# A change to a kernel

A Trainium2 kernel in raw Bass for eight cores. Each change is traced through the code before it is run; then its result is given, and at the end why.

## The inputs

The reference program's inputs, by name, type and shape, before any split over the cores:

~~~text
L0_attn_x: float32 [8, 2048, 1024]
L0_attn_time_decay: float32 [1024]
L0_attn_time_first: float32 [1024]
L0_attn_time_mix_k: float32 [1, 1, 1024]
L0_attn_time_mix_v: float32 [1, 1, 1024]
L0_attn_time_mix_r: float32 [1, 1, 1024]
L0_attn_W_k: float32 [1024, 1024]
L0_attn_W_v: float32 [1024, 1024]
L0_attn_W_r: float32 [1024, 1024]
L0_attn_W_o: float32 [1024, 1024]
L0_ffn_wqkv: float32 [2, 1024, 1536]
L0_ffn_q_scale: float32 [2, 64]
L0_ffn_k_scale: float32 [2, 64]
L0_ffn_wo: float32 [2, 512, 1024]
L0_ffn_ln_g: float32 [2, 1024]
L0_ffn_ln_b: float32 [2, 1024]
L0_ffn_w1: float32 [2, 1024, 5460]
L0_ffn_b1: float32 [2, 5460]
L0_ffn_w2: float32 [2, 2730, 1024]
L0_ffn_b2: float32 [2, 1024]
~~~

## The kernel

This version passes the check below. Parts that the changes do not touch are left out, as marked.

~~~python
import math
import numpy as np
from contextlib import ExitStack
import concourse.bass as bass
import concourse.mybir as mybir
from concourse.bass_utils import run_bass_kernel_spmd
F32 = mybir.dt.float32
BF16 = mybir.dt.bfloat16
AF = mybir.ActivationFunctionType
ALU = mybir.AluOpType
AX = mybir.AxisListType
T = 2048
D = 1024
# ... lines 14 to 22 left out
FT = 512
NF = T // FT
NT = T // 128
NPS = 4 * NF
# ... lines 27 to 73 left out
        self.sem = sem
# ... lines 75 to 77 left out
    def tick(self, *name):
        self.n += 1
        if name:
            self.table[name] = self.n
        return 1
    def at(self, *name):
        return self.table.get(name, 1) if self.dry else self.table[name]
# ... lines 85 to 91 left out
def build(nc):
    dt = lambda nm, shp, k=None: (nc.dram_tensor(nm, shp, F32, kind=k)
                                  if k else nc.dram_tensor(nm, shp, F32)).ap()
    x_h = dt("x", [T, D], "ExternalInput")
    out_h = dt("out", [T, D], "ExternalOutput")
# ... lines 97 to 101 left out
    qks_h = dt("qks", [2, 256], "ExternalInput")
    wkT_h = dt("wkT", [D, D], "ExternalInput")
    wvT_h = dt("wvT", [D, D], "ExternalInput")
    wrT_h = dt("wrT", [D, D], "ExternalInput")
    woT_h = dt("woT", [D, D], "ExternalInput")
    wqkv_h = dt("wqkv", [2, D, 1536], "ExternalInput")
    wof_h = dt("wof", [2, INNER, D], "ExternalInput")
    w1i_h = dt("w1i", [2, D, NSLOT * 128], "ExternalInput")
    w2p_h = dt("w2p", [2, NJ * 128, D], "ExternalInput")
    x1_h = nc.dram_tensor("x1", [T, D], BF16).ap()
    ya_h = dt("ya", [T + 1, D])
    yb_h = dt("yb", [T + 1, D])
    b2r_h = dt("b2r", [2, D], "ExternalInput")
    es = ExitStack()
    with es:
        sem = lambda nm: es.enter_context(nc.semaphore(nm))
        pe_done, dve_done, act_done, pool_done = (
            Done(sem("pe_done")), Done(sem("dve_done")),
            Done(sem("act_done")), Done(sem("pool_done")))
        ENGINES = (pe_done, dve_done, act_done, pool_done)
        smw_in, cbf_in, zero_out = sem("smw_in"), sem("cbf_in"), sem("zero_out")
        wk_in, wv_in, wr_in = ([sem(f"{nm}{h}_in") for h in range(2)]
                               for nm in ("wk", "wv", "wr"))
# ... lines 125 to 127 left out
        x1_out = [sem(f"x1_{k}_out") for k in range(2)]
        y0_out = [sem(f"y0_{k}_out") for k in range(2)]
# ... lines 130 to 140 left out
        yf_out = [[sem(f"yf{l}{k}_out") for k in range(3)] for l in range(2)]
# ... lines 142 to 146 left out
        def cbf(nm, r0=0, r1=128):
            o, w = cbf_off[nm]
            return CBF[r0:r1, o:o + w]
        def smw(nm):
            o, w = SMALL_OFF[nm]
            return SMW[:, o:o + w]
        front = ExitStack()
        fsb = lambda nm, shp, dty: front.enter_context(
            nc.sbuf_tensor(nm, shp, dty))
        WK = fsb("WK", [128, CH, D], BF16)
        WV = fsb("WV", [128, CH, D], BF16)
        WR = fsb("WR", [128, CH, D], BF16)
        WO = fsb("WO", [128, CH, D], BF16)
        XA = fsb("XA", [128, 2, D], F32)
        XB = fsb("XB", [128, 2, D], F32)
        HT = fsb("HT", [128, 2, D], BF16)
        H = fsb("H", [128, 2, CH, FT + 2], BF16)
        DX = fsb("DX", [128, CH, FT], BF16)
        XK = fsb("XK", [128, CH, FT], BF16)
        XV = fsb("XV", [128, CH, FT], BF16)
        XR = fsb("XR", [128, CH, FT], BF16)
        WKVR = fsb("WKVR", [128, 2, CH, FT], BF16)
        PP = fsb("PP", [128, 2, FT + 1], F32)
        DD = fsb("DD", [128, 2, FT], F32)
        E1 = fsb("E1", [128, 2, FT], F32)
        DP = fsb("DP", [128, 2, FT], F32)
        E2 = fsb("E2", [128, 2, FT], BF16)
        SG = fsb("SG", [128, 2, 2, FT], BF16)
        RG = fsb("RG", [128, 2, 2, FT], BF16)
        VT = fsb("VT", [128, 2, 2, FT], BF16)
        BB = fsb("BB", [128, 2, FT + 2], BF16)
        AA = fsb("AA", [128, 2, FT + 2], BF16)
        UN = fsb("UN", [128, 2, FT], BF16)
        QD = fsb("QD", [128, 2, FT], F32)
        RQ = fsb("RQ", [128, 2, FT], BF16)
        Z = fsb("Z", [128, 2, D], F32)
        X1T = fsb("X1T", [128, 2, D], BF16)
        CPP = fsb("CPP", [128, CH], F32)
        CBB = fsb("CBB", [128, CH], BF16)
        CAA = fsb("CAA", [128, CH], BF16)
        NU = fsb("NU", [128, CH], F32)
# ... lines 188 to 196 stand in the diff
        front.close()
        class Attn:
            def __init__(self, l):
# ... lines 200 to 204 left out
                self.WOF = asb("WOF", [128, 4, D], BF16)
# ... lines 206 to 216 left out
                self.YT = asb("YT", [128, 4, D], BF16)
                self.HQ = asb("HQ", [128, 2, CH, 128], BF16)
                self.RT = asb("RT", [128, 2, 4, 256], F32)
                self.QKS = asb("QKS", [128, 256], F32)
# ... lines 221 to 226 left out
                self.YR = asb("YR", [128, 3, D], F32)
# ... lines 228 to 241 left out
            def wo(self, half):
                return self.bank(3 + half)
# ... lines 244 to 249 left out
        class Ffn:
            def __init__(self, l):
# ... lines 252 to 260 left out
                self.ZN = bsb("ZN", [128, 4, D], BF16)
                self.YL = bsb("YL", [128, 2, D], F32)
                self.YS = bsb("YS", [128, 3, D], F32)
                self.B2 = bsb("B2B", [128, D], F32)
                self.GE = bsb("GE", [128, 2, FT], BF16)
                self.X1 = bsb("X1T", [128, 2, D], BF16)
# ... lines 267 to 275 left out
        A, F = [], []
        for l in range(2):
            A.append(Attn(l))
            F.append(Ffn(l))
# ... lines 280 to 285 stand in the diff
            return 5 * ps + j + 5
        def rot_r(ps, j):
            return 5 * ps + 2 + j + 5
# ... lines 289 to 291 left out
        for ps_ in range(NPS):
            for j_ in range(2):
                ROT[rot_v(ps_, j_)] = ("vt", ps_, j_)
                ROT[rot_r(ps_, j_)] = ("rg", ps_, j_)
# ... lines 296 to 316 left out
            i.then_inc(pe_done.sem, pe_done.tick(*name))
        def out_pe(pe, g):
            bb, tc = g // 4, g % 4
# ... lines 320 to 330 stand in the diff
                i.then_inc(pe_done.sem, pe_done.tick("o", g, half))
        def rwkv_pe(pe):
            pe.wait_ge(cbf_in, 16)
            for t in range(5):
                tr_pe(pe, t)
            for ps in range(NPS + 5):
                b, p = ps // 4, ps % 4
                if ps < NPS:
                    if p == 0:
                        pe.wait_ge(dve_done.sem, dve_done.at("mix", 0, b))
                    if b == 0 and p % 2 == 0:
                        pe.wait_ge(wk_in[p // 2], 16)
                    if ps >= 2:
                        pe.wait_ge(dve_done.sem, dve_done.at("dd", ps - 2))
                    for j in range(2):
                        gemm_pe(pe, kpair(ps, j), WK, XK, 2 * p + j, "k", ps, j)
                    if p == 0:
                        pe.wait_ge(dve_done.sem, dve_done.at("mix", 1, b))
# ... lines 349 to 353 left out
                    if p == 0:
                        pe.wait_ge(dve_done.sem, dve_done.at("mix", 2, b))
# ... lines 356 to 373 left out
        def hq_pe(pe, l, n):
            R = A[l]
# ... lines 376 to 383 left out
        def qkv_pe(pe, l, n, w):
            R = A[l]
            if w == 0:
# ... lines 387 to 390 left out
                elif n > 2:
# ... lines 392 to 403 left out
        def score_pe(pe, l, n, hp):
            R = A[l]
# ... lines 406 to 415 left out
            elif hp == 1:
                pe.wait_ge(act_done.sem, act_done.at("ex", l, n, 0, 1))
                if n:
                    pe.wait_ge(dve_done.sem, dve_done.at("on", l, n - 1))
                    qk_tr(pe, R.spare(1), R.OTK[:, (n - 1) % 2, :])
            elif hp == 2:
# ... lines 422 to 454 left out
        def ptr_pe(pe, l, n, hp, h):
            R = A[l]
# ... lines 457 to 461 left out
            elif u:
# ... lines 463 to 468 left out
        def pv_pe(pe, l, n, hp):
            R = A[l]
# ... lines 471 to 473 left out
                    pe.wait_ge(dve_done.sem, dve_done.at("on", l, n - 1))
# ... lines 475 to 488 left out
        def wo_pe(pe, l, n, half):
            R = A[l]
            if half == 0:
# ... lines 492 to 497 left out
            for kc in range(4):
                i = pe.matmul(R.wo(half), R.OF[:, n % 2, kc, :],
                              R.WOF[:, kc, half * 512:half * 512 + 512],
                              start=(kc == 0), stop=(kc == 3))
            i.then_inc(pe_done.sem, pe_done.tick("wo", l, n, half))
# ... lines 503 to 508 stand in the diff
                for w in range(3):
                    qkv_pe(pe, l, n, w)
            pe.wait_ge(pool_done.sem, pool_done.at("qb", l, 0))
# ... lines 512 to 549 left out
            pe.wait_ge(dve_done.sem, dve_done.at("on", l, NT - 1))
# ... lines 551 to 554 left out
        def zt_pe(pe, l, fb, p):
            R = F[l]
            pe.wait_ge(dve_done.sem, dve_done.at("zn", l, fb, 2 * p + 1))
            for half in range(2):
                if fb or p:
                    pe.wait_ge(dve_done.sem,
                               dve_done.at("hb", l, fb if p else fb - 1, 1 - p, half))
                for tt in range(2):
                    for cc in range(4):
                        c = half * 4 + cc
                        i = pe.transpose(
                            R.TP[half][:, cc * 256 + tt * 128:cc * 256 + tt * 128 + 128],
                            R.ZN[:, 2 * p + tt, c * 128:c * 128 + 128], cbf("ident"))
                i.then_inc(pe_done.sem, pe_done.tick("zt", l, fb, p, half))
        def ffn_pe(pe, l):
# ... lines 570 to 572 left out
            for fb in range(NF):
# ... lines 574 to 593 left out
                for tc in range(4):
                    for half in range(2):
                        first = tc == 0 and half == 0
# ... lines 597 to 600 left out
                        elif fb or tc:
                            pe.wait_ge(dve_done.sem,
                                       dve_done.at("ys", l, fb, tc - 1, half) if tc
                                       else dve_done.at("ys", l, fb - 1, 3, 1))
                        for j in range(NJ):
                            if first and j >= NJ - 2:
                                pe.wait_ge(dve_done.sem, dve_done.at("hact", l, fb, j))
                            i = pe.matmul(R.BY[half][:],
                                          R.HACT[:, j, tc * 128:tc * 128 + 128],
                                          R.W2P[:, j, half * 512:half * 512 + 512],
                                          start=(j == 0), stop=(j == NJ - 1))
                        i.then_inc(pe_done.sem, pe_done.tick("w2", l, fb, tc, half))
                    if tc < 2 and fb + 1 < NF:
                        zt_pe(pe, l, fb + 1, tc)
        def stats_v(v, BS, MV, srcs, *name):
            for h in range(2):
                if dve_done.n:
                    v.wait_ge(dve_done.sem, dve_done.n)
                v.bn_stats(BS[:, 6 * h:6 * h + 6], srcs[h]
                           ).then_inc(dve_done.sem, dve_done.tick())
            v.wait_ge(dve_done.sem, dve_done.n)
            v.bn_aggr(MV, BS[:]).then_inc(dve_done.sem, dve_done.tick(*name))
        def ln1_v(v, t):
# ... lines 624 to 636 stand in the diff
            v.wait_ge(act_done.sem, act_done.at("r2", g))
            if g >= 2:
                v.wait_ge(act_done.sem, act_done.at("y0", g - 2))
                v.wait_ge(y0_out[g % 2], 16 * (g // 2))
            else:
# ... lines 642 to 652 stand in the diff
                v.wait_ge(pool_done.sem, pool_done.at("hc", b))
                v.wait_ge(act_done.sem, act_done.at("sc", 2, b - 1))
            for q in range(2):
                cs = slice(4 * q, 4 * q + 4)
                v.tensor_tensor(DX[:, cs, :], H[:, b % 2, cs, 2:FT + 2],
                                H[:, b % 2, cs, 1:FT + 1], ALU.subtract
                                ).then_inc(dve_done.sem, dve_done.tick("dx", b, q))
        def mix_v(v, m, b):
            X = (XK, XV, XR)[m]
            v.wait_ge(act_done.sem, act_done.at("sc", m, b))
            for q in range(2):
                cs = slice(4 * q, 4 * q + 4)
                v.tensor_tensor(X[:, cs, :], X[:, cs, :], H[:, b % 2, cs, 2:FT + 2],
                                ALU.add
                                ).then_inc(dve_done.sem, dve_done.tick("mix", m, b))
        def decay_v(v, ps):
            p = ps % 4
            for j in range(2):
                oc = 2 * p + j
                v.wait_ge(pe_done.sem, pe_done.at("k", ps, j))
                if ps and j == 0:
                    v.wait_ge(pool_done.sem, pool_done.at("po", ps - 1))
                    v.wait_ge(dve_done.sem, dve_done.at("dd", ps - 1))
                v.tensor_tensor_scan(PP[:, j, 1:FT + 1],
                                     smw("w")[:, oc:oc + 1].to_broadcast([128, FT]),
# ... lines 678 to 684 left out
            v.tensor_tensor(DD[:], PP[:, :, 0:FT],
                            PK[:, o:o + 1024].rearrange("p (j n) -> p j n", j=2),
                            ALU.subtract).then_inc(dve_done.sem, dve_done.tick("dd", ps))
            v.wait_ge(dve_done.sem, dve_done.at("dd", ps))
# ... lines 689 to 691 left out
            for j in range(2):
                oc = 2 * p + j
                v.tensor_scalar(E1[:, j, :], DD[:, j, :], smw("w")[:, oc:oc + 1], 0.0,
                                ALU.add, ALU.min
                                ).then_inc(dve_done.sem, dve_done.tick("d1", ps, j))
            for j in range(2):
                oc = 2 * p + j
                v.tensor_scalar(DP[:, j, :], DD[:, j, :], smw("w")[:, oc:oc + 1], 0.0,
                                ALU.add, ALU.max
                                ).then_inc(dve_done.sem, dve_done.tick("d2", ps, j))
        def wkv_v(v, ps):
            b, p, k = ps // 4, ps % 4, ps % 2
            v.wait_ge(act_done.sem, act_done.at("rq", ps))
            v.wait_ge(dve_done.sem, dve_done.at("nm", ps))
            v.tensor_tensor(UN[:], UN[:], RQ[:], ALU.mult
                            ).then_inc(dve_done.sem, dve_done.tick("nq", ps))
            v.wait_ge(dve_done.sem, dve_done.at("nq", ps))
            v.wait_ge(act_done.sem, act_done.at("rg", ps, 1))
            if b >= 2:
                v.wait_ge(pe_done.sem, pe_done.at("o", 4 * (b - 2) + 3, 1))
            v.tensor_tensor(WKVR[:, b % 2, 2 * p:2 * p + 2, :], UN[:], RG[:, k], ALU.mult
                            ).then_inc(dve_done.sem, dve_done.tick("wk", ps))
        def state_v(v, ps):
# ... lines 715 to 719 left out
            for j in range(2):
                oc = 2 * p + j
                v.tensor_tensor_scan(BB[:, j, 2:FT + 2], E1[:, j, :], E2[:, j, :],
                                     CBB[:, oc:oc + 1], ALU.mult, ALU.add
                                     ).then_inc(dve_done.sem, dve_done.tick("bb", ps, j))
            v.wait_ge(act_done.sem, act_done.at("vt", ps, 1))
            if ps:
                v.wait_ge(dve_done.sem, dve_done.at("wk", ps - 1))
            v.tensor_tensor(UN[:], E2[:], VT[:, k], ALU.mult
# ... lines 729 to 732 left out
            if ps:
                v.wait_ge(act_done.sem, act_done.at("rq", ps - 1))
            v.scalar_tensor_tensor(QD[:], BB[:, :, 1:FT + 1], 1.0, SG[:, k],
                                   ALU.subtract, ALU.mult
                                   ).then_inc(dve_done.sem, dve_done.tick("qd", ps))
            v.wait_ge(dve_done.sem, dve_done.at("un", ps))
            for j in range(2):
                oc = 2 * p + j
                v.tensor_tensor_scan(AA[:, j, 2:FT + 2], E1[:, j, :], UN[:, j, :],
                                     CAA[:, oc:oc + 1], ALU.mult, ALU.add
# ... lines 743 to 745 left out
            v.tensor_tensor(UN[:], AA[:, :, 1:FT + 1], VT[:, k], ALU.subtract
                            ).then_inc(dve_done.sem, dve_done.tick("av", ps))
            v.wait_ge(dve_done.sem, dve_done.at("av", ps))
            v.tensor_tensor(UN[:], UN[:], SG[:, k], ALU.mult
# ... lines 750 to 753 left out
        def rwkv_v(v):
            v.wait_ge(smw_in, 16)
            v.tensor_scalar(NU[:], smw("u"), -1.0, None, ALU.mult
                            ).then_inc(dve_done.sem, dve_done.tick("nu"))
            for m, nm in enumerate(("tmk", "tmv", "tmr")):
                v.tensor_scalar(TM[:, m, :], smw(nm), 1.0, None, ALU.subtract
# ... lines 760 to 766 left out
            for ps in range(NPS + 6):
                p = ps % 4
                g = ps - 6
                if ps < NPS:
# ... lines 771 to 773 left out
                if 1 <= ps <= NPS:
# ... lines 775 to 777 left out
                last = p == 3 and ps + 1 < NPS
# ... lines 779 to 782 left out
                if ps < NPS:
# ... lines 784 to 790 left out
        def hq_v(v, l, n):
            R = A[l]
# ... lines 793 to 798 left out
        def rope_v(v, l, n, w):
            R = A[l]
# ... lines 801 to 813 left out
            v.tensor_tensor(t1, qk, rt[:, 0, w].unsqueeze(1).to_broadcast([128, 8, 64]),
                            ALU.mult).then_inc(dve_done.sem, dve_done.tick())
            v.tensor_tensor(t2[:, :, 0:32], qk[:, :, 32:64],
                            rt[:, 1, w, 0:32].unsqueeze(1).to_broadcast([128, 8, 32]),
                            ALU.mult).then_inc(dve_done.sem, dve_done.tick())
            v.tensor_tensor(t2[:, :, 32:64], qk[:, :, 0:32],
                            rt[:, 1, w, 32:64].unsqueeze(1).to_broadcast([128, 8, 32]),
                            ALU.mult).then_inc(dve_done.sem, dve_done.tick("t2", l, n, w))
        def ss_v(v, l, n):
            R = A[l]
# ... lines 824 to 831 left out
        def kb_v(v, l, n):
# ... lines 833 to 838 left out
            v.tensor_tensor(R.QKB[:, n % 2, 512:1024].rearrange("p (h d) -> p h d", h=8),
                            R.T1[:, n % 2, 512:1024].rearrange("p (h d) -> p h d", h=8),
                            R.RN[:, n % 4, 8:16].unsqueeze(2).to_broadcast([128, 8, 64]),
                            ALU.mult
                            ).then_inc(dve_done.sem, dve_done.tick("kb", l, n))
        def max_v(v, l, n, hp):
            R = A[l]
# ... lines 846 to 856 left out
            v.tensor_tensor(R.NB[:, u % 2, :], R.MX[:, u % 2, :],
                            R.RN[:, n % 4, 2 * hp:2 * hp + 2], ALU.mult
                            ).then_inc(dve_done.sem, dve_done.tick("nb", l, n, hp))
        def pt_v(v, l, n, hp):
            R = A[l]
# ... lines 862 to 868 left out
        def on_v(v, l, n):
            R = A[l]
            v.wait_ge(act_done.sem, act_done.at("ex", l, n, 3, 1))
            if n >= 2:
                v.wait_ge(dve_done.sem, dve_done.at("on", l, n - 2))
# ... lines 874 to 877 left out
            v.tensor_tensor(R.OTK[:, n % 2, :].rearrange("p (h d) -> p h d", h=8),
                            R.o().rearrange("p (h d) -> p h d", h=8),
                            R.RC[:, n % 2, :].unsqueeze(2).to_broadcast([128, 8, 64]),
                            ALU.mult
                            ).then_inc(dve_done.sem, dve_done.tick("on", l, n))
        def ya_v(v, l, n, half):
            R = A[l]
            if half == 0:
                v.wait_ge(yr_in[l][n % 3], 16 * (n // 3 + 1))
            v.wait_ge(pe_done.sem, pe_done.at("wo", l, n, half))
            yr = R.YR[:, n % 3, half * 512:half * 512 + 512]
            v.tensor_tensor(yr, yr, R.wo(half), ALU.add
                            ).then_inc(dve_done.sem, dve_done.tick("ya", l, n, half))
# ... lines 891 to 943 left out
        def zn_v(v, l, fb, p):
# ... lines 945 to 948 left out
            for k in range(2):
                v.wait_ge(dve_done.sem, dve_done.n)
                v.tensor_scalar(R.ZN[:, 2 * p + k, :], R.YL[:, k, :],
                                R.MV[:, k, 0:1], R.MV[:, k, 2:3],
                                ALU.subtract, ALU.mult
                                ).then_inc(dve_done.sem,
                                           dve_done.tick("zn", l, fb, 2 * p + k))
        def hb_v(v, l, fb, p):
            R = F[l]
            for half in range(2):
                v.wait_ge(pe_done.sem, pe_done.at("zt", l, fb, p, half))
                for cc in range(4):
                    c = half * 4 + cc
                    v.wait_ge(dve_done.sem, dve_done.n)
                    v.tensor_scalar(R.HB[:, c, p * 256:p * 256 + 256],
                                    R.TP[half][:, cc * 256:cc * 256 + 256],
                                    smw(f"lng{l}")[:, c:c + 1],
                                    smw(f"lnb{l}")[:, c:c + 1], ALU.mult, ALU.add
                                    ).then_inc(dve_done.sem,
                                               dve_done.tick("hb", l, fb, p, half))
        def ffn_v(v, l):
# ... lines 970 to 975 left out
            for fb in range(NF):
                for j in range(NJ):
# ... lines 978 to 981 left out
                    v.scalar_tensor_tensor(R.HACT[:, j, :], R.BA[jp][:],
                                           smw(f"b1i{l}")[:, 2 * j:2 * j + 1],
                                           R.GE[:, jp, :], ALU.add, ALU.mult
                                           ).then_inc(dve_done.sem,
                                                      dve_done.tick("hact", l, fb, j))
                    if fb + 1 < NF and j in (7, 15):
                        zs_v(v, l, fb + 1, j // 8)
                    if fb + 1 < NF and j in (9, 17):
                        zn_v(v, l, fb + 1, j // 8 - 1)
                for tc in range(4):
                    n = 4 * fb + tc
                    for half in range(2):
                        v.wait_ge(pe_done.sem, pe_done.at("w2", l, fb, tc, half))
                        v.wait_ge(pool_done.sem, pool_done.at("yb2", l, n))
                        v.wait_ge(dve_done.sem, dve_done.n)
                        ys = R.YS[:, n % 3, half * 512:half * 512 + 512]
                        v.tensor_tensor(ys, ys, R.BY[half][:], ALU.add
                                        ).then_inc(dve_done.sem,
                                                   dve_done.tick("ys", l, fb, tc, half))
                    if l == 1:
                        lnstat_v(v, R, R.YS[:, n % 3, :], 2 + n % 2, "fv", n)
                    if tc < 2 and fb + 1 < NF:
                        hb_v(v, l, fb + 1, tc)
                    if l == 1:
                        v.wait_ge(act_done.sem, act_done.at("fr", n))
                        v.wait_ge(dve_done.sem, dve_done.n)
                        v.tensor_scalar(R.YS[:, n % 3, :], R.YS[:, n % 3, :],
                                        R.MV[:, 2 + n % 2, 0:1],
                                        R.MV[:, 2 + n % 2, 2:3],
                                        ALU.subtract, ALU.mult
                                        ).then_inc(dve_done.sem,
                                                   dve_done.tick("fn", n))
        def rstd1_s(s, MV, ready, *name):
            s.wait_ge(dve_done.sem, ready)
            s.activation(MV[:, 2:3], MV[:, 1:2], AF.Ln, bias=smw("eps")
                         ).then_inc(act_done.sem, act_done.tick())
            s.wait_ge(act_done.sem, act_done.n)
# ... lines 1019 to 1030 stand in the diff
            s.wait_ge(pe_done.sem, pe_done.at("tr", t))
            if b >= 2 and tc == 0:
                s.wait_ge(dve_done.sem, dve_done.at("mix", 2, b - 2))
# ... lines 1034 to 1037 left out
        def sc_s(s, m, b):
# ... lines 1039 to 1041 left out
            for c in range(CH):
                s.wait_ge(dve_done.sem, dve_done.at("dx", b, c // 4))
                s.activation(X[:, c, :], DX[:, c, :], AF.Copy, scale=TM[:, m, c:c + 1]
                             ).then_inc(act_done.sem, act_done.tick("sc", m, b))
        def vr_s(s, ps):
# ... lines 1047 to 1053 left out
            if ps >= 2:
                s.wait_ge(dve_done.sem, dve_done.at("wk", ps - 2))
            for j in range(2):
                s.wait_ge(pe_done.sem, pe_done.at("r", ps, j))
                s.activation(RG[:, k, j, :], rot(rot_r(ps, j)), AF.Sigmoid
                             ).then_inc(act_done.sem, act_done.tick("rg", ps, j))
        def sg_s(s, ps):
            p, k = ps % 4, ps % 2
            s.wait_ge(dve_done.sem, dve_done.at("dd", ps))
            for j in range(2):
                oc = 2 * p + j
                s.activation(SG[:, k, j, :], DD[:, j, :], AF.Sigmoid,
                             bias=NU[:, oc:oc + 1]
                             ).then_inc(act_done.sem, act_done.tick("sg", ps, j))
        def e_s(s, ps):
            s.wait_ge(dve_done.sem, dve_done.at("d1", ps, 1))
            s.activation(E1[:], E1[:], AF.Exp
# ... lines 1071 to 1074 left out
            s.activation(E2[:], DP[:], AF.Exp, scale=-1.0
                         ).then_inc(act_done.sem, act_done.tick("e2", ps))
        def rq_s(s, ps):
            s.wait_ge(dve_done.sem, dve_done.at("qd", ps))
            s.activation(QD[:], QD[:], AF.Ln, bias=smw("one9")
                         ).then_inc(act_done.sem, act_done.tick("lq", ps))
            s.wait_ge(act_done.sem, act_done.at("lq", ps))
            if ps:
                s.wait_ge(dve_done.sem, dve_done.at("nq", ps - 1))
# ... lines 1084 to 1091 stand in the diff
                         bias=MV2[:, g % 2, 3:4]
                         ).then_inc(act_done.sem, act_done.tick("x1", g))
            s.wait_ge(pool_done.sem, pool_done.at("n3", g))
            s.wait_ge(act_done.sem, act_done.at("x1", g))
            s.activation(Z[:, g % 2, :], Z[:, g % 2, :], AF.Identity,
                         bias=MV3[:, g % 2, 3:4], scale=MV3[:, g % 2, 2:3]
                         ).then_inc(act_done.sem, act_done.tick("y0", g))
        def rwkv_s(s):
# ... lines 1100 to 1107 left out
            for ps in range(NPS + 6):
                p = ps % 4
                g = ps - 6
                last = p == 3 and ps + 1 < NPS
                if ps < NPS:
                    vr_s(s, ps)
                    sg_s(s, ps)
                if 0 <= g < NT:
                    rstd1_s(s, MV2[:, g % 2, :], dve_done.at("m2", g), "r2", g)
                if ps < NPS:
# ... lines 1118 to 1126 left out
                if ps < NPS:
# ... lines 1128 to 1133 left out
        def sq_s(s, l, n, w):
            R = A[l]
# ... lines 1136 to 1138 left out
            elif n:
                s.wait_ge(dve_done.sem, dve_done.at("sr", l, n - 1))
            s.activation(R.SQ[:, 512 * w:512 * w + 512], R.qkv(n, w), AF.Square
                         ).then_inc(act_done.sem, act_done.tick("sq", l, n, w))
        def vr_s2(s, l, n):
            R = A[l]
# ... lines 1145 to 1147 left out
        def rn_s(s, l, n):
            R = A[l]
# ... lines 1150 to 1152 left out
            s.activation(R.RN[:, n % 4, :], R.SS[:, n % 2, :], AF.Ln
                         ).then_inc(act_done.sem, act_done.tick("ln", l, n))
            s.wait_ge(act_done.sem, act_done.at("ln", l, n))
            s.activation(R.RN[:, n % 4, :], R.RN[:, n % 4, :], AF.Exp, scale=-0.5
                         ).then_inc(act_done.sem, act_done.tick("rn", l, n))
        def qz_s(s, l, n):
            R = A[l]
# ... lines 1160 to 1170 left out
        def kr_s(s, l, n):
            R = A[l]
# ... lines 1173 to 1181 left out
        def ex_s(s, l, n, hp, h):
            R = A[l]
# ... lines 1184 to 1192 left out
            s.activation(R.PRB[:, u % 2, h, 0:nk], S[:, 640 * h:640 * h + nk],
                         AF.Exp, bias=R.NB[:, u % 2, h:h + 1],
                         scale=R.RN[:, n % 4, 2 * hp + h:2 * hp + h + 1],
                         accum_out=R.SM[:, n % 2, 2 * hp + h:2 * hp + h + 1]
                         ).then_inc(act_done.sem, act_done.tick("ex", l, n, hp, h))
        def pt_s(s, l, n, hp):
            R = A[l]
# ... lines 1200 to 1206 left out
        def of_s(s, l, n):
            R = A[l]
# ... lines 1209 to 1252 left out
        def rstd_s(s, R, k, w, ready, *name):
            s.wait_ge(dve_done.sem, ready)
            s.wait_ge(act_done.sem, act_done.n)
            s.activation(R.MV[:, k:k + w, 2:3], R.MV[:, k:k + w, 1:2], AF.Ln,
                         bias=smw("eps")).then_inc(act_done.sem, act_done.tick())
            s.wait_ge(act_done.sem, act_done.n)
            s.activation(R.MV[:, k:k + w, 2:3], R.MV[:, k:k + w, 2:3], AF.Exp,
                         scale=-0.5).then_inc(act_done.sem, act_done.tick(*name))
        def ffn_s(s, l):
# ... lines 1262 to 1264 left out
            for fb in range(NF):
                for j in range(NJ):
# ... lines 1267 to 1273 left out
                    s.activation(R.GE[:, jp, :], R.BG[jp][:], AF.Gelu,
                                 bias=smw(f"b1i{l}")[:, 2 * j + 1:2 * j + 2]
                                 ).then_inc(act_done.sem,
                                            act_done.tick("gelu", l, fb, j))
                    if fb + 1 < NF and j in (7, 15):
# ... lines 1279 to 1282 left out
                    n = 4 * fb + tc
                    rstd_s(s, R, 2 + n % 2, 1, dve_done.at("fv", n), "fr", n)
        def negmean_g(g, MV, ready, *name):
# ... lines 1286 to 1295 stand in the diff
            if ps:
                g.wait_ge(dve_done.sem, dve_done.at("dd", ps - 1))
            g.tensor_copy(PP[:, :, 0:1], CPP[:, cs].unsqueeze(2)
# ... lines 1299 to 1301 left out
            g.tensor_copy(CPP[:, cs].unsqueeze(2), PP[:, :, FT:FT + 1]
                          ).then_inc(pool_done.sem, pool_done.tick("po", ps))
# ... lines 1304 to 1318 left out
        def front_g(g):
# ... lines 1320 to 1328 left out
            g.memset(Z[0:1, 1, :], 0.0).then_inc(pool_done.sem, pool_done.tick("zrow"))
# ... lines 1330 to 1337 left out
            for ps in range(NPS + 6):
                q = ps - 6
                if ps < NPS:
# ... lines 1341 to 1346 stand in the diff
                    if b >= 2:
                        g.wait_ge(dve_done.sem, dve_done.at("dx", b - 2, 1))
                    g.tensor_copy(H[:, b % 2, :, 1:2], H[:, 1 - b % 2, :, FT + 1:FT + 2]
                                  ).then_inc(pool_done.sem, pool_done.tick("hc", b))
# ... lines 1351 to 1359 stand in the diff
                if uses > 0:
                    e.wait_ge(sems[k], 16 * uses)
        def wof_g(g, l):
            g.dma_start(out=A[l].WOF[:], in_=wof_h[l].rearrange("(kc p) o -> p kc o", p=128)
                        ).then_inc(wa_in[l], 16)
        def wa_g(g, l):
            g.dma_start(out=A[l].WQKV[:], in_=wqkv_h[l].rearrange("(c p) o -> p c o", p=128)
                        ).then_inc(wa_in[l], 16)
            if l == 0:
                wof_g(g, 0)
# ... lines 1370 to 1375 stand in the diff
                        ).then_inc(yt_in[l][n % 4], 16)
            g.dma_start(out=R.YT[:, n % 4, 512:1024], in_=ya_h[r0:r0 + 128, 512:1024]
                        ).then_inc(yt_in[l][n % 4], 16)
        def rt_g(g, l, fb):
            R = A[l]
# ... lines 1381 to 1384 left out
            g.tensor_tensor(rt, rt, R.QKS[:].unsqueeze(1).to_broadcast([128, 4, 256]),
                            ALU.mult
                            ).then_inc(pool_done.sem, pool_done.tick("rt", l, fb))
        def qkb_g(g, l, n):
            R = A[l]
# ... lines 1390 to 1396 left out
            g.wait_ge(dve_done.sem, dve_done.at("t2", l, n, 1))
            g.tensor_tensor(R.T1[:, p, 512:1024], R.T1[:, p, 512:1024],
                            R.T2[:, p, 512:1024], ALU.add
# ... lines 1400 to 1416 stand in the diff
                g.wait_ge(pool_done.sem, pool_done.at("qz", l, h))
            rt_g(g, l, 0)
            qkb_g(g, l, 0)
            qkb_g(g, l, 1)
            for n in range(4, 7):
                yt_g(g, l, n)
            for n in range(NT):
# ... lines 1424 to 1427 left out
                if n + 7 < NT:
                    yt_g(g, l, n + 7)
# ... lines 1430 to 1452 left out
        def ffn_g(g, l):
# ... lines 1454 to 1463 left out
            for n in range(4 * NF):
                if l == 0 and n == 4 * NF - 4:
                    g.wait_ge(pe_done.sem, pe_done.at("w1a", 0, NF - 1, NJ - 1))
                    wa_g(g, 1)
                if l == 1 and n:
                    fo_g(g, n - 1)
                if n + 2 < 4 * NF:
                    yb2_g(g, l, n + 2)
            if l == 1:
                fo_g(g, 4 * NF - 1)
# ... lines 1474 to 1483 left out
        def front_y(y):
# ... lines 1485 to 1488 left out
            y.dma_start(out=ya_h[0:1, :], in_=Z[0:1, 1, :]).then_inc(zero_out, 16)
            y.dma_start(out=yb_h[0:1, :], in_=Z[0:1, 1, :]).then_inc(zero_out, 16)
            xb_y(y, 0)
            xb_y(y, 1)
            for ps in range(NPS + 6):
# ... lines 1494 to 1496 left out
                if 0 <= g < NT:
                    if g + 2 < NT:
                        xb_y(y, g + 2)
                    y.wait_ge(act_done.sem, act_done.at("x1", g))
                    y.dma_start(out=x1_h[g * 128:g * 128 + 128, :], in_=X1T[:, g % 2, :]
                                ).then_inc(x1_out[g % 2], 16)
# ... lines 1503 to 1509 stand in the diff
                        in_=ya_h[1 + n * 128:1 + n * 128 + 128, :]
                        ).then_inc(yr_in[l][n % 3], 16)
        def rt_y(y, l, fb):
            if fb >= 2:
                y.wait_ge(dve_done.sem, dve_done.at("t2", l, 4 * fb - 5, 1))
            y.dma_start(out=A[l].RT[:, fb % 2, :, :],
# ... lines 1516 to 1533 stand in the diff
                if n % 4 == 3 and n // 4 + 2 < NF:
                    rt_y(y, l, n // 4 + 2)
                y.wait_ge(dve_done.sem, dve_done.at("ya", l, n, 1))
                y.dma_start(out=yb_h[1 + n * 128:1 + n * 128 + 128, :],
                            in_=R.YR[:, n % 3, :]
                            ).then_inc(ya_out[l][n % 3], 16)
                if n + 3 < NT:
                    yr_y(y, l, n + 3)
# ... lines 1542 to 1555 left out
        def ys_y(y, l, n):
            R = F[l]
            if n >= 3:
                y.wait_ge(yf_out[l][n % 3], 16 * (n // 3))
# ... lines 1560 to 1566 left out
        def ffn_y(y, l):
            R = F[l]
            y.wait_ge(pe_done.sem, pe_done.at("wo", l, NT - 1, 1))
            wait_stores(y, ya_out[l], 4 * NF)
            y.dma_start(out=R.B2[:], in_=b2r_h[l:l + 1, :].to_broadcast([128, D])
# ... lines 1572 to 1575 left out
            for fb in range(NF):
                if fb + 1 < NF:
                    yl_y(y, l, fb + 1)
                for tc in range(4):
                    n = 4 * fb + tc
                    if n + 2 < 4 * NF:
                        ys_y(y, l, n + 2)
                    if l == 0:
                        y.wait_ge(dve_done.sem, dve_done.at("ys", l, fb, tc, 1))
                        y.dma_start(out=ya_h[1 + n * 128:1 + n * 128 + 128, :],
                                    in_=R.YS[:, n % 3, :]
                                    ).then_inc(yf_out[l][n % 3], 16)
                    else:
                        y.wait_ge(pool_done.sem, pool_done.at("fo", n))
                        y.dma_start(out=out_h[n * 128:n * 128 + 128, :],
                                    in_=R.YS[:, n % 3, :]
                                    ).then_inc(yf_out[l][n % 3], 16)
            if l == 1:
                wait_stores(y, yf_out[1], 4 * NF)
# ... lines 1595 to 1614 left out
        def sync_program(y):
            front_y(y)
            for l in range(2):
                attn_y(y, l)
# ... lines 1619 to 1633 left out
SMALL_SEGS = [("eps", 1), ("one9", 1),
# ... lines 1635 to 1645 left out
def _small_params(inp):
# ... lines 1647 to 1650 left out
    put("eps", np.full((128, 1), 1e-5, np.float32))
# ... lines 1652 to 1669 left out
def _prep_weights(inp):
# ... lines 1671 to 1682 left out
    w1i = np.zeros((2, D, NSLOT, 128), np.float32)
# ... lines 1684 to 1687 left out
    d["w1i"] = w1i.reshape(2, D, NSLOT * 128)
    w2 = inp["L0_ffn_w2"]
    w2p = np.zeros((2, NJ * 128, D), np.float32)
    w2p[:, :HID, :] = w2
# ... lines 1692 to 1712 left out
~~~

## The check

Each version is built for the chip and then run in the instruction-level simulator with its race detector on. The run must end, and the outputs must be finite and agree with the reference within bounds. A version can fail by a data race, a semaphore race, a deadlock, NaN or inf, wrong values, a read of memory that it has not written, or a refusal by the build. The simulator fills memory that was never written with NaN and refuses most reads of bytes that still belong to an earlier tile.

## Change 1, to the kernel above

~~~diff
--- before.py
+++ after.py
@@ -188,9 +188,10 @@
         TM = fsb("TM", [128, 3, CH], F32)
         BS1 = fsb("BS1", [128, 12], F32)
         BS2 = fsb("BS2", [128, 12], F32)
-        MV1 = fsb("MV1", [128, 2, 4], F32)
+        MV1 = fsb("MV1", [128, NT, 4], F32)
         MV2 = fsb("MV2", [128, 2, 4], F32)
         MV3 = fsb("MV3", [128, 2, 4], F32)
+        ZJ = fsb("ZJ", [128, D], BF16)
         PK = front.enter_context(nc.psum_tensor("pk", [128, 2048], F32))
         PR = front.enter_context(nc.psum_tensor("pr", [128, 1024], F32))
         PO = front.enter_context(nc.psum_tensor("po", [128, 1024], F32))
@@ -280,6 +281,8 @@
         def kpair(ps, j):
             o = 1024 * (ps % 2) + 512 * j
             return PK[:, o:o + 512]
+        def po(g):
+            return PK[:, 0:1024] if g in (13, 15) else PO[:, 0:1024]
         def rot(n):
             return PR[:, 512 * (n % 2):512 * (n % 2) + 512]
         def rot_v(ps, j):
@@ -320,11 +323,13 @@
             pe.wait_ge(dve_done.sem, dve_done.at("wk", 4 * bb + 3))
             if g == 0:
                 pe.wait_ge(wo_in, 16)
+            elif g == 13:
+                pe.wait_ge(dve_done.sem, dve_done.at("dd", NPS - 2))
             else:
-                pe.wait_ge(dve_done.sem, dve_done.at("z", g - 1, 1))
+                pe.wait_ge(dve_done.sem, dve_done.at("z", g - 2 if g > 13 else g - 1, 1))
             for half in range(2):
                 for kc in range(CH):
-                    i = pe.matmul(PO[:, 512 * half:512 * half + 512],
+                    i = pe.matmul(po(g)[:, 512 * half:512 * half + 512],
                                   WKVR[:, bb % 2, kc, tc * 128:tc * 128 + 128],
                                   WO[:, kc, 512 * half:512 * half + 512],
                                   start=(kc == 0), stop=(kc == CH - 1))
@@ -503,6 +508,13 @@
         def attn_pe(pe, l):
             R = A[l]
             for n in range(3):
+                if l == 0:
+                    if n == 0:
+                        pe.wait_ge(dve_done.sem, dve_done.at("dd", NPS - 1))
+                    elif n == 1:
+                        pe.wait_ge(act_done.sem, act_done.at("rg", NPS - 1, 1))
+                    else:
+                        pe.wait_ge(dve_done.sem, dve_done.at("z", NT - 1, 1))
                 hq_pe(pe, l, n)
             pe.wait_ge(wa_in[l], 32)
             for n in range(2):
@@ -624,13 +636,13 @@
             v.wait_ge(xa_in[t % 2], 16 * (t // 2 + 1))
             if t >= 2:
                 v.wait_ge(act_done.sem, act_done.at("h", t - 2))
-            stats_v(v, BS1, MV1[:, t % 2, 0:2],
+            stats_v(v, BS1, MV1[:, t, 0:2],
                     [XA[:, t % 2, 0:512], XA[:, t % 2, 512:1024]], "m1", t)
         def ln2_v(v, g):
             v.wait_ge(pe_done.sem, pe_done.at("o", g, 1))
             if g >= 2:
                 v.wait_ge(act_done.sem, act_done.at("x1", g - 2))
-            stats_v(v, BS2, MV2[:, g % 2, 0:2], [PO[:, 0:512], PO[:, 512:1024]],
+            stats_v(v, BS2, MV2[:, g % 2, 0:2], [po(g)[:, 0:512], po(g)[:, 512:1024]],
                     "m2", g)
         def z_v(v, g):
             v.wait_ge(xb_in[g % 2], 16 * (g // 2 + 1))
@@ -642,11 +654,9 @@
                 v.wait_ge(zero_out, 32)
             for h in range(2):
                 hs = slice(512 * h, 512 * h + 512)
-                v.scalar_tensor_tensor(Z[:, g % 2, hs], PO[:, hs], MV2[:, g % 2, 2:3],
+                v.scalar_tensor_tensor(Z[:, g % 2, hs], po(g)[:, hs], MV2[:, g % 2, 2:3],
                                        XB[:, g % 2, hs], ALU.mult, ALU.add
                                        ).then_inc(dve_done.sem, dve_done.tick("z", g, h))
-            stats_v(v, BS2, MV3[:, g % 2, 0:2],
-                    [Z[:, g % 2, 0:512], Z[:, g % 2, 512:1024]], "m3", g)
         def dx_v(v, b):
             v.wait_ge(act_done.sem, act_done.at("ht", 4 * b + 3))
             if b:
@@ -1019,12 +1029,12 @@
             s.activation(MV[:, 2:3], MV[:, 2:3], AF.Exp, scale=-0.5
                          ).then_inc(act_done.sem, act_done.tick(*name))
         def h_s(s, t):
-            rstd1_s(s, MV1[:, t % 2, :], dve_done.at("m1", t), "r1", t)
+            rstd1_s(s, MV1[:, t, :], dve_done.at("m1", t), "r1", t)
             s.wait_ge(pool_done.sem, pool_done.at("n1", t))
             if t >= 2:
                 s.wait_ge(pe_done.sem, pe_done.at("tr", t - 2))
             s.activation(HT[:, t % 2, :], XA[:, t % 2, :], AF.Identity,
-                         bias=MV1[:, t % 2, 3:4], scale=MV1[:, t % 2, 2:3]
+                         bias=MV1[:, t, 3:4], scale=MV1[:, t, 2:3]
                          ).then_inc(act_done.sem, act_done.tick("h", t))
         def ht_s(s, t):
             b, tc = t // 4, t % 4
@@ -1084,8 +1094,20 @@
             s.activation(RQ[:], QD[:], AF.Exp, scale=-1.0
                          ).then_inc(act_done.sem, act_done.tick("rq", ps))
         def y0_s(s, g):
-            rstd1_s(s, MV3[:, g % 2, :], dve_done.at("m3", g), "r3", g)
-            s.wait_ge(pool_done.sem, pool_done.at("n2", g))
+            s.wait_ge(dve_done.sem, dve_done.at("z", g, 1))
+            s.wait_ge(pool_done.sem, pool_done.at("nz", g))
+            if g:
+                s.wait_ge(act_done.sem, act_done.at("sz", g - 1))
+            s.activation(ZJ[:], Z[:, g % 2, :], AF.Square, bias=MV3[:, g % 2, 0:1],
+                         accum_out=MV3[:, g % 2, 1:2]
+                         ).then_inc(act_done.sem, act_done.tick("sz", g))
+            s.wait_ge(act_done.sem, act_done.at("sz", g))
+            s.activation(MV3[:, g % 2, 2:3], MV3[:, g % 2, 1:2], AF.Ln,
+                         scale=1.0 / D, bias=smw("eps")
+                         ).then_inc(act_done.sem, act_done.tick("l3", g))
+            s.wait_ge(act_done.sem, act_done.at("l3", g))
+            s.activation(MV3[:, g % 2, 2:3], MV3[:, g % 2, 2:3], AF.Exp, scale=-0.5
+                         ).then_inc(act_done.sem, act_done.tick("r3", g))
             if g >= 2:
                 s.wait_ge(x1_out[g % 2], 16 * (g // 2))
             s.activation(X1T[:, g % 2, :], Z[:, g % 2, :], AF.Identity,
@@ -1286,10 +1308,23 @@
             g.wait_ge(act_done.sem, ready)
             g.tensor_scalar(MV[:, 3:4], MV[:, 0:1], MV[:, 2:3], -1.0, ALU.mult, ALU.mult
                             ).then_inc(pool_done.sem, pool_done.tick(*name))
+        def nz_g(g, q):
+            g.wait_ge(dve_done.sem, dve_done.at("m1", q))
+            g.wait_ge(pool_done.sem, pool_done.at("n2", q))
+            if q >= 2:
+                g.wait_ge(act_done.sem, act_done.at("y0", q - 2))
+            g.tensor_tensor(MV3[:, q % 2, 0:1], MV2[:, q % 2, 3:4], MV1[:, q, 0:1],
+                            ALU.subtract
+                            ).then_inc(pool_done.sem, pool_done.tick("nz", q))
+        def n3_g(g, q):
+            g.wait_ge(act_done.sem, act_done.at("r3", q))
+            g.tensor_tensor(MV3[:, q % 2, 3:4], MV3[:, q % 2, 0:1], MV3[:, q % 2, 2:3],
+                            ALU.mult
+                            ).then_inc(pool_done.sem, pool_done.tick("n3", q))
         def n1_g(g, t):
             if t >= 2:
                 g.wait_ge(act_done.sem, act_done.at("h", t - 2))
-            negmean_g(g, MV1[:, t % 2, :], act_done.at("r1", t), "n1", t)
+            negmean_g(g, MV1[:, t, :], act_done.at("r1", t), "n1", t)
         def carry_g(g, ps):
             p = ps % 4
             cs = slice(2 * p, 2 * p + 2)
@@ -1341,6 +1376,7 @@
                     carry_g(g, ps)
                 if 0 <= q < NT:
                     negmean_g(g, MV2[:, q % 2, :], act_done.at("r2", q), "n2", q)
+                    nz_g(g, q)
                 if ps % 4 == 2 and ps + 2 < NPS:
                     b = ps // 4 + 1
                     g.wait_ge(act_done.sem, act_done.at("ht", 4 * b - 1))
@@ -1351,9 +1387,20 @@
                 if ps + 6 < NT:
                     n1_g(g, ps + 6)
                 if 0 <= q < NT:
-                    negmean_g(g, MV3[:, q % 2, :], act_done.at("r3", q), "n3", q)
+                    n3_g(g, q)
                 if ps < NPS:
                     carry2_g(g, ps)
+                elif ps == NPS:
+                    g.wait_ge(pe_done.sem, pe_done.at("r", NPS - 1, 1))
+                    g.wait_ge(dve_done.sem, dve_done.at("mix", 2, NF - 1))
+                    wa_g(g, 0)
+                elif ps == NPS + 1:
+                    g.wait_ge(dve_done.sem, dve_done.at("wk", NPS - 1))
+                    g.wait_ge(act_done.sem, act_done.at("rq", NPS - 1))
+                    yt_g(g, 0, 0)
+                    yt_g(g, 0, 1)
+                elif ps <= NPS + 3:
+                    yt_g(g, 0, ps - NPS)
         def wait_stores(e, sems, n):
             for k in range(len(sems)):
                 uses = (n - k + len(sems) - 1) // len(sems)
@@ -1370,6 +1417,12 @@
         def yt_g(g, l, n):
             R = A[l]
             r0 = n * 128
+            if l == 0:
+                g.wait_ge(y0_out[n % 2], 16 * (n // 2 + 1))
+                if n:
+                    g.wait_ge(y0_out[(n - 1) % 2], 16 * ((n - 1) // 2 + 1))
+                else:
+                    g.wait_ge(zero_out, 32)
             if n >= 4:
                 g.wait_ge(pe_done.sem, pe_done.at("ht", l, n - 4))
             g.dma_start(out=R.YT[:, n % 4, 0:512], in_=ya_h[r0 + 1:r0 + 129, 0:512]
@@ -1400,17 +1453,14 @@
                             ).then_inc(pool_done.sem, pool_done.tick("ka", l, n))
         def attn_g(g, l):
             R = A[l]
-            if l == 0:
-                wait_stores(g, x1_out, NT)
-                wait_stores(g, y0_out, NT)
-                wa_g(g, 0)
-                g.wait_ge(zero_out, 32)
-            else:
+            if l:
                 g.wait_ge(pe_done.sem, pe_done.at("w2", 0, NF - 1, 3, 1))
                 wait_stores(g, yf_out[0], 4 * NF)
                 wof_g(g, 1)
-            for n in range(4):
-                yt_g(g, l, n)
+                for n in range(4):
+                    yt_g(g, l, n)
+            else:
+                g.wait_ge(pool_done.sem, pool_done.at("n3", NT - 1))
             for h in range(2):
                 g.memset(R.QZ[64 - 64 * h:128 - 64 * h, h, :, :, :], 0.0
                          ).then_inc(pool_done.sem, pool_done.tick("qz", l, h))
@@ -1503,7 +1553,13 @@
                     y.wait_ge(act_done.sem, act_done.at("y0", g))
                     y.dma_start(out=ya_h[1 + g * 128:1 + g * 128 + 128, :],
                                 in_=Z[:, g % 2, :]).then_inc(y0_out[g % 2], 16)
+                if ps == NPS + 1:
+                    y.wait_ge(dve_done.sem, dve_done.at("wk", NPS - 1))
+                    y.wait_ge(act_done.sem, act_done.at("rq", NPS - 1))
+                    tables_y(y, 0)
         def yr_y(y, l, n):
+            if l == 0:
+                y.wait_ge(y0_out[n % 2], 16 * (n // 2 + 1))
             if n >= 3:
                 y.wait_ge(ya_out[l][n % 3], 16 * (n // 3))
             y.dma_start(out=A[l].YR[:, n % 3, :],
@@ -1516,18 +1572,17 @@
                         in_=rot_h[fb * FT:fb * FT + FT, :]
                         .rearrange("(t p) c -> p t c", p=128)
                         ).then_inc(rot_in[l][fb % 2], 16)
-        def attn_y(y, l):
-            R = A[l]
-            if l == 0:
-                wait_stores(y, x1_out, NT)
-                wait_stores(y, y0_out, NT)
-            else:
-                y.wait_ge(pe_done.sem, pe_done.at("w2", 0, NF - 1, 3, 1))
-                wait_stores(y, yf_out[0], 4 * NF)
-            y.dma_start(out=R.QKS[:], in_=qks_h[l:l + 1, :].to_broadcast([128, 256])
+        def tables_y(y, l):
+            y.dma_start(out=A[l].QKS[:], in_=qks_h[l:l + 1, :].to_broadcast([128, 256])
                         ).then_inc(qks_in[l], 16)
             rt_y(y, l, 0)
             rt_y(y, l, 1)
+        def attn_y(y, l):
+            R = A[l]
+            if l:
+                y.wait_ge(pe_done.sem, pe_done.at("w2", 0, NF - 1, 3, 1))
+                wait_stores(y, yf_out[0], 4 * NF)
+                tables_y(y, 1)
             for n in range(3):
                 yr_y(y, l, n)
             for n in range(NT):
~~~

### Trace

1. Hunks in order.
- MV1 grows to NT = 16 slots; a new bf16 ZJ is added.
- po(g) sends g = 13 and 15 to PK[:, 0:1024].
- out_pe changes its waits and its output.
- attn_pe gains three waits before hq_pe for l = 0.
- ln1_v, h_s and n1_g index MV1 by t; ln2_v and z_v read po(g); z_v loses the "m3" statistics.
- y0_s computes the variance by Square with accum_out.
- nz_g and n3_g are new on Pool.
- front_g issues wa_g and yt_g early.
- yt_g and yr_y gain y0_out waits.
- attn_g and attn_y lose wait_stores on x1_out and y0_out.
- tables_y is split out and called at ps = 17.

2. Space. Printed front tiles per partition: weights 65536, XA and XB 16384, HT 4096, H 16448, DX/XK/XV/XR 32768, WKVR 16384, PP 4104, DD/E1/DP 12288, E2 2048, SG/RG/VT 12288, BB and AA 4112, UN 2048, QD 4096, RQ 2048, Z 8192, X1T 4096. That is 206936, and the small tiles bring the old sum to 207320. The change adds 224 + 2048, giving 209592. Against the roughly 208 KiB that the Trainium skill's SBUF page gives, about 3,200 bytes remain for CBF and SMW, whose widths are left out. Nothing printed shows an overflow.

3. PSUM rotation. Can o(13) overwrite a live PK half? kpair(14, j) uses PK[:, 0:1024] and kpair(15, j) uses 1024:2048. `dve_done.at("dd", NPS - 2)` is dd(14), the last read of the low half. o(14) returns to PO, last used by g = 12, and waits z(12, 1). o(15) reuses PK and waits z(13, 1). ln2_v and z_v read through the same po(g). During o(13), dd(15) may read the other half, which is different banks. The rotation holds.

4. Arithmetic. Z = PO·rstd + XB, and n2 = −mean(PO)·rstd, so mean Z = m1 − n2 if XB and XA hold the same rows of x (the load lines are left out). nz computes MV2[3] − MV1[0] = −mean Z. Square(Z + bias) summed and scaled by 1/D in Ln with eps gives the variance; n3 multiplies −mean by rstd. X1T still uses Z with bias n2. The values agree.

5. MV3 and ZJ hazards. For g = 2, nz(2) waits y0(0), which follows sz(0), l3(0), r3(0) and n3(0); slot 0 is free. sz(g) waits sz(g−1), later in the ACT count than l3(g−2), so the ZJ and MV3[1] rewrites are ordered. l3 waits sz and r3 waits l3. The dropped n2 wait before x1 is covered: nz(g) has a higher Pool count and itself waits n2(g). All scalars are fp32 SBUF, and Pool touches no PSUM. z_v waits y0(g−2), which follows sz(g−2). Closed.

6. MV1. m1(t) now goes to its own slot, so nz_g at q = 15 reads statistics no later tile overwrites; `g.wait_ge(dve_done.sem, dve_done.at("m1", q))` orders that read.

7. Deadlock? Pool at ps = 16 waits r(15, 1) and mix(2, 3), both from work already queued. At ps = 17 it waits wk(15), which needs rg(15), rq(15) and o(7, 1), none of which follow Pool's ps = 17 work. yt_g(0..3) wait stores 0..3. yt_g(4..6) wait ht(0..2), and hq_pe(2) waits z(15, 1), independent of them. No cycle.

8. y0_out thresholds. yt_g(1) waits y0_out[1] ≥ 16 and y0_out[0] ≥ 16; yt_g(15) waits 128 on both. z_v(g) requires store g−2 complete before y0(g) can exist, so one store per semaphore is in flight and each count has one meaning. The row shift of one is covered by the n−1 wait, and row 0 by zero_out. yr_y(n) needs only store n.

9. Early loads over the front tiles. WQKV is 24576 bytes and WOF 8192, together exactly WK plus WV if they come first; r(15, 1) ends those PE reads, as matmuls complete in order. The offsets of YT, RT, QKS and YR depend on lines left out, as do the banks of hq_pe. Whether YT or YR falls on WKVR or Z cannot be settled here.

10. The removed waits. Both Pool and Sync lost `wait_stores(…, x1_out, NT)`. Who now waits for the last x1 stores? Each x1_out[k] receives 8 × 16 = 128. The remaining printed wait is in y0_s: `s.wait_ge(x1_out[g % 2], 16 * (g // 2))`, whose maximum at g = 14 and 15 is 112. This covers stores 0 to 13. Stores 14 and 15 have no printed waiter.

11. Does another wait imply them? yt_g(15) waits y0_out for stores 14 and 15, issued on Sync after the x1 stores. The Trainium skill's DMA page says a later DMA's completion does not in general show that an earlier one has landed, and that a dependent DMA must wait on the first one's semaphore. The kernel's own style agrees: ffn_y waits ya_out although Sync issued those stores.

12. What meets those stores? The writes go to x1_h rows 1792 to 2047; x1_h is internal DRAM, and the FFN tile R.X1, [128, 2, D] bf16, fits its reload, though that line is left out. The store also reads front X1T, whose bytes go to later tiles after front.close(). In the old version both queues had passed 128 on each semaphore before either access; now neither has in any printed line.

13. Weighing. The arithmetic, PK rotation and MV3 chain close. The weak place is the pair of unwaited x1 stores: in time they would land long before use, but a detector that wants a wait on their own semaphore would find none printed before the x1 reload or reuse of X1T. A hidden wait, or a detector taking one queue as ordered, would make it pass. The forecast leans to a data race, with a pass quite possible.

Verdict before the run: it fails with a data race (chance of passing: 45 in 100).

### Result

The version passed the check. It also gave the right result on a Trainium2 chip.

## Why change 1 passed

A near version failed with a data race:

~~~text
RaceCondition: Serialization hazard (Pool instruction with Q7 core 4 writing SBUF partitions 64-79 then Pool instruction with Q7 core 0 writing SBUF partitions 64-79): the earlier instruction is Pool instruction #190 and engine Pool is only synchronized with Pool instructions through #189 when the current instruction issues; two Q7 cores both reading, or both writing, the same 16 SBUF partitions at the same time can corrupt data and hang the Pool engine (seen on trn2 hardware). Make the Pool engine wait for the earlier instruction's completion before it issues the current one.
Earlier instruction:
[cut]
~~~

From that version to this one:

~~~diff
--- before.py
+++ after.py
@@ -1460,4 +1460,6 @@
                 for n in range(4):
                     yt_g(g, l, n)
+            else:
+                g.wait_ge(pool_done.sem, pool_done.at("n3", NT - 1))
             for h in range(2):
                 g.memset(R.QZ[64 - 64 * h:128 - 64 * h, h, :, :, :], 0.0
~~~

The version passes. Its most fragile place is the handover on the Pool queue from `front_g` to `attn_g` for l = 0.

The last compute that the printed `front_g` loop issues is `n3_g(g, NT - 1)`, a `tensor_tensor` on MV3 over all 128 partitions. With operand start 0, its core 4 serves partitions 64-79. Next comes `g.memset(R.QZ[64 - 64 * h:128 - 64 * h, h, :, :, :], 0.0`. For h = 0 it starts at partition 64, and cores are counted from the operand's start, so its core 0 serves 64-79. Two Q7 cores would then write the same 16 partitions, although MV3 and QZ are different buffers.

The rule comes from the message: Pool must wait for the earlier instruction's completion. The GPSIMD page supports it, since consecutive Pool instructions are no barrier between cores.

The line that keeps it right is `g.wait_ge(pool_done.sem, pool_done.at("n3", NT - 1))`. The near version differs only by lacking it, and was refused with core 4 then core 0 on 64-79, synchronized through #189 while the earlier instruction was #190. The message names neither instruction, but the printed lines fit one pair. `n3_g(g, NT - 1)` waits r3(15), which follows nz(15), so Pool is then synchronized through nz(15), the compute just before it, and without the `else` arm nothing waits for n3(15) before the h = 0 memset. The second memset starts at partition 0 and follows one starting at 64; the printed `g.wait_ge(pool_done.sem, pool_done.at("qz", l, h))` stands between them.

The trace in hindsight. The forecast was wrong. Step 10 found no printed waiter for the last two x1 stores, and step 13 turned that into a lean towards a race. Steps 12 and 13 did note that the reload of `R.X1` is left out and that a hidden wait would make the version pass, so an ordering there was neither shown nor excluded; the lean was not earned. The run reports no race on these stores.

No step visited the added `else` arm in `attn_g`. Step 1 listed only the lost waits and step 7 checked Pool only for deadlock. The wait on `"n3", NT - 1` directly before a memset starting at partition 64 shows the real risk: a full-width Pool compute followed by one from another start partition. Step 5 considered Pool hazards only through shared buffers.

Step 3 also slips where it says that dd(15) may read the other half during o(13). `out_pe` first waits wk(15), which comes after dd(15) on the Vector queue, so dd(15) has finished by then; the step's conclusion stands.

To carry over. When a change makes two Pool compute instructions neighbours and their operands start at different partitions, map each one's cores from its own start and look for a Pool wait between them, even if the buffers differ.
